# A change to a kernel

A Trainium2 kernel in raw Bass. Each change is traced through the code before it is run; then its result is given, and at the end why.

## The inputs

From the reference program:

~~~python
kernel_name = 'mk_metaformer_d4_conv_nhwc384_r4_c60a18'
~~~

The reference program's inputs, by name, type and shape:

~~~text
x: float32 [16, 16, 16, 96]
L0_conv_Wqkv: float32 [96, 288]
L0_conv_bqkv: float32 [288]
L0_conv_Wm: float32 [96, 96]
L0_conv_bm: float32 [96]
L0_conv_rel_table: float32 [49, 3]
L0_ffn_W1: float32 [384, 96]
L0_ffn_b1: float32 [384]
L0_ffn_W2: float32 [96, 384]
L0_ffn_b2: float32 [96]
L1_conv_w_qkv: float32 [96, 288]
L1_conv_w_out: float32 [96, 96]
L1_conv_b_out: float32 [96]
L1_ffn_gate_w: float32 [96, 4]
L1_ffn_gate_b: float32 [4]
L1_ffn_w1: float32 [4, 96, 384]
L1_ffn_b1: float32 [4, 384]
L1_ffn_w2: float32 [4, 384, 96]
L1_ffn_b2: float32 [4, 96]
L2_conv_w_pw1: float32 [96, 192]
L2_conv_star_scale: float32 [1]
L2_conv_star_bias: float32 [1]
L2_conv_w1: float32 [2, 8, 24, 24]
L2_conv_b1: float32 [2, 8, 24]
L2_conv_w2: float32 [2, 8, 24, 24]
L2_conv_b2: float32 [2, 8, 24]
L2_conv_w_pw2: float32 [192, 96]
L2_ffn_gate_w: float32 [96, 4]
L2_ffn_gate_b: float32 [4]
L2_ffn_w1: float32 [4, 96, 384]
L2_ffn_b1: float32 [4, 384]
L2_ffn_w2: float32 [4, 384, 96]
L2_ffn_b2: float32 [4, 96]
L3_conv_pwconv1_w: float32 [96, 192]
L3_conv_act1_scale: float32 [1]
L3_conv_act1_bias: float32 [1]
L3_conv_fc1_w: float32 [96, 24]
L3_conv_mlp_scale: float32 [1]
L3_conv_mlp_bias: float32 [1]
L3_conv_fc2_w: float32 [24, 768]
L3_conv_complex_weights: float32 [14, 8, 4, 2]
L3_conv_pwconv2_w: float32 [192, 96]
L3_ffn_gate_w: float32 [96, 4]
L3_ffn_gate_b: float32 [4]
L3_ffn_w1: float32 [4, 96, 384]
L3_ffn_b1: float32 [4, 384]
L3_ffn_w2: float32 [4, 384, 96]
L3_ffn_b2: float32 [4, 96]
~~~

## The kernel

This version passes the check below. Parts that the changes do not touch are left out, as marked.

~~~python
import numpy as np
import concourse.bass as bass
from concourse import mybir
from contextlib import ExitStack
F32 = mybir.dt.float32
F32R = mybir.dt.float32r
ALU = mybir.AluOpType
ACT = mybir.ActivationFunctionType
AX = mybir.AxisListType
P = 128
IMGS, HW, C = 16, 16, 96
TOK = IMGS * HW * HW
TILES = TOK // P
GT = 4
GROUPS = TILES // GT
GTOK = GT * P
HEADS, DH = 3, 32
QSCALE = DH ** -0.5
HID, EXP = 384, 4
CH = HID // P
CK = EXP * CH
MED = 192
WF = HW // 2 + 1
FR = HW * WF
# ... lines 25 to 35 left out
def program(nc, a, out):
    ctx = ExitStack()
    with ctx:
        def sb(name, shape, dt=F32):
            return ctx.enter_context(nc.sbuf_tensor(name, shape, dt))
        def sem(name):
            return ctx.enter_context(nc.semaphore(name))
        PS = ctx.enter_context(nc.psum_tensor("PS", [P, 8, 512], F32))
        def bank(i, n=512, rows=P):
            return PS[0:rows, i, 0:n]
        TB = bank(7, 512, C)
# ... lines 47 to 59 left out
        XH = [sb(f"XH{i}", [P, GTOK], F32R) for i in range(2)]
        XL = [sb(f"XL{i}", [P, GTOK], F32R) for i in range(2)]
# ... lines 62 to 107 left out
        XS = [[XH[0][:], FHL[:, 0:GTOK], FHL[:, GTOK:2 * GTOK]], [XH[1][:], FHL[:, 2 * GTOK:3 * GTOK], X4[:]]]
# ... lines 109 to 126 left out
        FDFT = sb("FDFT", [P, 2, 2 * FR])
# ... lines 128 to 133 left out
        BL, BK, BR = 8, 24, 32
        BW = [sb(f"BW{i}", [P, BL // 2, P]) for i in range(2)]
        BB = [sb(f"BB{i}", [P, BL // 2]) for i in range(2)]
        hflat = [H[i][:, :, :].rearrange("p a b -> p (a b)") for i in range(2)]
        WID = (2 * P, MED)
        R, HH = ([hflat[0][:, o:o + GT * w].rearrange("p (t m) -> p t m", t=GT) for w in WID] for o in (0, 1024))
        XP = [hflat[0][:, o:o + 1152].rearrange("p (q i f) -> p q i f", q=4, i=2) for o in (2048, 3200)]
        O1 = hflat[0][:, 4352:4352 + 1152].rearrange("p (q n) -> p q n", q=4)
        Z = hflat[1][:, 4608:4608 + 1152].rearrange("p (q n) -> p q n", q=4)
# ... lines 143 to 155 left out
        RB = sb("RB", [112, FR])
        CW = sb("CW", [NF, 3 * FR])
        CWS = sb("CWS", [P, 3 * FR], F32R)
# ... lines 159 to 180 left out
        xu = [sem(f"x_updated{i}") for i in range(8)]
# ... lines 182 to 186 left out
            sem(n) for n in ("ft_pe", "fh_a", "fl_v", "fu_pe", "y1_a", "ab_v", "gm1_v", "gm2_v", "g1_pe", "g2_pe"))
        qs1_v, qs2_v = sem("qs1_v"), sem("qs2_v")
        fst_v, fag_p, fxn_p = (sem(n) for n in ("fst_v", "fag_p", "fxn_p"))
        cl_v, ge_a, fd_pe, y2_v = (sem(n) for n in ("cl_v", "ge_a", "fd_pe", "y2_v"))
        up_pe, gelu_a, dn_pe, gate_v, gexp_p, comb_v = (
            sem(n) for n in ("up_pe", "gelu_a", "dn_pe", "gate_v", "gexp_p", "comb_v"))
        part_v, row_d = sem("part_v"), sem("row_d")
        low_d = [sem(f"low_d{i}") for i in range(2)]
        h_pe, r_a, sq_a, h_v, dft_pe, xf_a, m1_pe, o1_a, m2_pe, z_a = (
            sem(n) for n in ("h_pe", "r_a", "sq_a", "h_v", "dft_pe", "xf_a", "m1_pe", "o1_a", "m2_pe", "z_a"))
        c_v, zx_p, o_v, pp_pe, ps_a, id_pe = (sem(n) for n in ("c_v", "zx_p", "o_v", "pp_pe", "ps_a", "id_pe"))
        cw_pe, cw_a, w_pe, prod_v, y_p, pool_v, f1_pe, rt_a, rt_v, f2_pe, rt_pe, rt_x, le_a = (
            sem(n) for n in ("cw_pe", "cw_a", "w_pe", "prod_v", "y_p", "pool_v", "f1_pe", "rt_a", "rt_v", "f2_pe",
                             "rt_pe", "rt_x", "le_a"))
        cw_v, rt_h, sq_v = sem("cw_v"), sem("rt_h"), sem("sq_v")
        stored, rt_m, gb_p, pad_v = (sem(n) for n in ("stored", "rt_m", "gb_p", "pad_v"))
        block = ctx.enter_context(nc.Block())
        EW, MW = (4, 14, 18), 8
# ... lines 205 to 211 stand in the diff
            return X[:, ds(g * (GT * C), GT * C)]
        def walk(eng, body, first, lo, hi, last):
            for g in range(first, lo):
                body(g, g % 2)
            with eng.Fori(0, (hi + 1 - lo) // 2) as pair:
                body(2 * pair + lo, lo % 2)
                body(2 * pair + (lo + 1), 1 - lo % 2)
            for g in range(hi + 1, last + 1):
                body(g, g % 2)
        def has(g, n, least=0, most=GROUPS - 1):
            return not isinstance(g, int) or least <= g + n <= most
        def after(eng, s, value):
            if not (isinstance(value, int) and value <= 0):
                eng.wait_ge(s, value)
        def attention_walk(eng, body):
# ... lines 227 to 234 stand in the diff
            return EPS[phase + 1] if isinstance(n, int) and n >= GROUPS else EPS[phase]
        @block.sync
        def _(sp):
            with nc.allow_non_contiguous_dma(reason="small weights"):
                n = TILES // 4
                for i in range(4):
                    sp.dma_start(X[:, i * n * C:(i + 1) * n * C].rearrange("p (i c) -> p i c", c=C),
                                 a["x"][i * n * P:(i + 1) * n * P, :].rearrange("(i p) c -> p i c", p=P))\
                      .then_inc(xin if i else x_first, 16)
                sp.dma_start(w1raw[:], a["L0_ffn_W1"].rearrange("(c p) i -> p c i", p=P)).then_inc(wffn, 16)
                sp.dma_start(w2raw[:], a["L0_ffn_W2"]).then_inc(wffn, 16)
                sp.dma_start(b1c[:], a["L0_ffn_b1"].rearrange("(c p) -> p c", p=P)).then_inc(wffn, 16)
                sp.dma_start(b2bc[:], a["L0_ffn_b2"].partition_broadcast(P)).then_inc(wffn, 16)
                def expert_rows(i):
                    sp.wait_ge(split_v, (4, EW[0] + 2, EW[1] + 2)[i])
                    sp.dma_start(raw[0:C, :].rearrange("c (e h) -> c e h", e=EXP),
                                 a[f"L{i + 1}_ffn_w1"].rearrange("e c h -> c e h")).then_inc(wm_s, 16)
                def low_rows(i):
# ... lines 253 to 259 left out
                def stack(e, g):
                    p = g % 2
                    sp.wait_ge(lo_v, 8 * (2 + 2 * e) + g + 1)
                    for j in range(3):
                        if j > 0:
                            sp.dma_start(XS[p][j][0:C].bitcast(F32), XH[p][0:C, :].bitcast(F32)).then_inc(low_d[p], 16)
                        sp.dma_start(XS[p][j][C:P].bitcast(F32), XL[p][j * 32:j * 32 + 32, :].bitcast(F32)).then_inc(low_d[p], 16)
                expert_rows(0)
                for _ in range(1):
# ... lines 269 to 296 left out
                    for l in range(2):
                        w, b = a[f"L2_conv_w{l + 1}"], a[f"L2_conv_b{l + 1}"]
                        for k in range(2):
                            for r in range(2):
# ... lines 301 to 304 left out
                                sp.dma_start(BB[l][64 * r + BR * k:64 * r + BR * k + BK, :],
# ... lines 306 to 317 left out
                for g in range(2, GROUPS):
                    stack(0, g)
                low_rows(2)
                for e in range(1, 3):
                    for g in range(GROUPS):
                        stack(e, g)
            for g in range(GROUPS):
                sp.wait_ge(xu[7], g + 1)
                sp.dma_start(out[g * GTOK:(g + 1) * GTOK, :].rearrange("(i p) c -> p i c", p=P),
                             X[:, g * GT * C:(g + 1) * GT * C].rearrange("p (i c) -> p i c", c=C)).then_inc(stored, 16)
            sp.wait_ge(stored, 16 * GROUPS)
        @block.gpsimd
        def _(pool):
# ... lines 331 to 356 left out
            def prep(phase, k, n):
                x = xg(n - GROUPS if isinstance(n, int) and n >= GROUPS else n)
                normalise(8 * k + n, eps_of(phase, n), GT, st_v, ag_p, x, XN[:], tp_pe, xn_p)
            def attention(phase, k):
                def body(g, p):
                    if has(g, 3, 2, PREPS[phase]):
                        prep(phase, k, g + 3)
                attention_walk(pool, body)
            def moe(phase, k, e):
                def body(g, p):
# ... lines 367 to 372 left out
                    if has(g, 0):
# ... lines 374 to 384 left out
                        pool.tensor_tensor(x, x, GB[:, :, 0, :], ALU.add).then_inc(xu[phase], 1)
                moe_walk(pool, body)
            def mixer2(g, p):
                if has(g, 0):
                    for j in range(4):
                        pool.wait_ge(z_a, 4 * g + j + 1)
                        after(pool, o_v, 4 * g)
                        pool.tensor_tensor(ZX[:, j, :], Z[:, j, :], XP[p][:, j, :, :].rearrange("p i f -> p (i f)"), ALU.add)\
# ... lines 393 to 402 left out
                if has(g, 3, 2, PREPS[6]):
                    prep(6, 5, g + 3)
            prep(0, 0, 0)
            prep(0, 0, 1)
            for i in range(2):
                ins = pool.memset(PA[i], 0.0)
            ins.then_inc(ms_p, 1)
            for i in range(2):
                pool.memset(BW[i][:], 0.0)
                pool.memset(BB[i][:], 0.0)
            pool.memset(PO[0][:], 0.0)
            pool.memset(PWr[0][:], 0.0).then_inc(ms_p, 1)
            pool.memset(PF[:], 0.0).then_inc(ms_p, 1)
            attention(0, 0)
            for q in range(FG):
                normalise(q, EPS_T, FT, fst_v, fag_p, X[:, q * FT * C:(q + 1) * FT * C], FX, ft_pe, fxn_p)
            prep(2, 1, 0)
            prep(2, 1, 1)
# ... lines 421 to 427 stand in the diff
        @block.scalar
        def _(act):
            with nc.allow_non_contiguous_dma(reason="small weights"):
                act.dma_start(ident[:], a["k_ident"]).then_inc(watt, 16)
                act.dma_start(raw[0:C, 0:3 * C], a["L0_conv_Wqkv"]).then_inc(watt, 16)
                act.wait_ge(ms_v, 1)
                act.dma_start(raw[C:C + 1, 0:3 * C], a["L0_conv_bqkv"].rearrange("(a n) -> a n", a=1)).then_inc(watt, 16)
                act.dma_start(EH, a["k_onehot"]).then_inc(watt, 16)
                act.dma_start(rel[:], a["L0_conv_rel_table"]).then_inc(watt, 16)
                act.dma_start(bm0[:], a["k_bm0"]).then_inc(watt, 16)
                act.dma_start(bm1[:], a["k_bm1"]).then_inc(watt, 16)
                act.dma_start(raw[0:C, 3 * C:6 * C], a["L1_conv_w_qkv"]).then_inc(watt, 16)
                act.dma_start(WM[0][0:C, :], a["L0_conv_Wm"]).then_inc(watt, 16)
                act.dma_start(WM[0][C:C + 1, :], a["L0_conv_bm"].rearrange("(a n) -> a n", a=1)).then_inc(watt, 16)
                act.dma_start(WM[1][0:C, :], a["L1_conv_w_out"]).then_inc(watt, 16)
                act.dma_start(WM[1][C:C + 1, :], a["L1_conv_b_out"].rearrange("(a n) -> a n", a=1)).then_inc(watt, 16)
            def prep_hi(m, p):
                act.wait_ge(tp_pe, m + 1)
                after(act, xt_used, m - 1)
                act.activation(XH[p][0:C, :], TB, ACT.Copy).then_inc(hi_a, 1)
            def ffn_hi(q):
                act.wait_ge(ft_pe, q + 1)
                act.activation(FH[0:C, :].rearrange("p (u n) -> p u n", u=2), PS[0:C, FT_BANKS[min(q, 1)], 0:3 * P], ACT.Copy)\
                   .then_inc(fh_a, 1)
            def attention(phase, ka):
                bs = 32 if ka == 0 else 64
                def body(g, p):
                    n, m = 8 * ka + g, 8 * ka + g
                    if ka == 0 and isinstance(g, int) and g == GROUPS - 1:
                        ffn_hi(0)
                    if has(g, 1) and ka == 1:
# ... lines 459 to 461 left out
                        S = PS[rows, 3:6, :].rearrange("p h (t j) -> p h t j", t=GT)[:, :, :, rows]
                        act.activation(SC[rows, :, :, 0:bs], S, ACT.Copy).then_inc(sc_a, 1)
                    if has(g, 0) and ka == 1:
                        after(act, pv_pe, n)
                        for h in range(2):
                            act.wait_ge(ptp_pe, 3 * g + h + 1)
                            act.activation(PT[:, h, :], bank(h), ACT.Copy).then_inc(pt_a, 1)
# ... lines 469 to 471 left out
                    if has(g, 0):
                        act.wait_ge(pv_pe, n + 1)
                        after(act, wo_pe, n)
                        act.activation(OT[0:C, :], bank(6, 512, C), ACT.Copy).then_inc(ot_a, 1)
                    if has(g, 2):
                        act.wait_ge(q_pe, n + 3)
                        after(act, s_pe, n + 2)
                        act.activation(qT[0:C, :], bank(0, 512, C), ACT.Copy, scale=QSCALE).then_inc(q_a, 1)
                        act.wait_ge(k_pe, n + 3)
                        for h in range(HEADS):
                            rows = slice(h * DH, (h + 1) * DH)
                            ins = act.activation(kT[rows, h, :], PS[rows, 1, :], ACT.Copy)
# ... lines 484 to 487 left out
                    if has(g, 1):
                        act.wait_ge(xt_used, m + 2)
                        act.activation(V[:].rearrange("p t c -> p (t c)"), bank(2, GT * C), ACT.Copy).then_inc(v_a, 1)
                    if has(g, 3, 2, PREPS[phase]):
                        prep_hi(m + 3, 1 - p)
                attention_walk(act, body)
# ... lines 494 to 496 left out
            for q in range(-1, FG):
                if 0 <= q + 1 < FG:
                    for j in range(6):
# ... lines 500 to 502 left out
                        act.activation(Y1[(q + 1) % 2][:, c, u * 3 * P:(u + 1) * 3 * P], bank(j % 3, 3 * P), ACT.Identity,
                                       bias=b1c[:, c:c + 1]).then_inc(y1_a, 1)
# ... lines 505 to 513 left out
            attention(2, 1)
            def moe(phase, k, e):
                def gelus(b, p, lo, hi):
                    for c in range(lo, hi):
                        act.wait_ge(up_pe, CK * b + c + 1)
                        after(act, dn_pe, 4 * b - 4)
                        act.activation(H[p][:, c, :], bank(c % 4), ACT.Gelu, bias=B1[e][:, c:c + 1]).then_inc(gelu_a, 1)
                def body(g, p):
                    if has(g, 2, 2, PREPS[phase]):
                        prep_hi(8 * k + g + 2, p)
                    if has(g, 1):
                        gelus(8 * e + g + 1, 1 - p, 0, CK)
                moe_walk(act, body)
            def mix_relu(kc, k, g):
                s = 8 * kc + g + 1
                after(act, h_v, 2 * s)
                act.wait_ge(h_pe, s + 1)
                for i in range(2):
# ... lines 532 to 538 stand in the diff
                        act.activation(R[kc][:, ts, :], R[kc][:, ts, :], ACT.Square).then_inc(sq_a, 1)
            def mix_spectrum(kc, g, p):
                s = 8 * kc + g + 1
                for n, j in enumerate(BY_IMAGE):
                    c, i = j // 2, j % 2
                    act.wait_ge(dft_pe, 4 * s + n + 1)
                    if kc == 0:
                        after(act, zx_p, 4 * g)
                    else:
                        after(act, prod_v, 12 * g)
                    if kc == 0:
                        for h in range(2):
                            for r in range(2):
                                ins = act.activation(XP[1 - p][64 * r:64 * r + 64, 2 * c + h, i, :],
                                                     PS[64 * h:64 * h + 64, DB[kc][j], r * FR:(r + 1) * FR], ACT.Copy)
                        ins.then_inc(xf_a, 1)
                    else:
                        act.activation(XF[1 - p][:, c, :, i, :],
                                       bank(DB[kc][j], 2 * FR, C).rearrange("p (r f) -> p r f", r=2), ACT.Copy).then_inc(xf_a, 1)
            def mix_out(kc, g):
                s = 8 * kc + g
                for i in range(2):
                    act.wait_ge(pp_pe, 2 * s + i + 1)
# ... lines 562 to 588 stand in the diff
                act.activation(hr[:], TB[0:24, 0:2], ACT.Relu, scale=1.0 / (HW * HW)).then_inc(rt_a, 1)
                act.wait_ge(rt_a, 2 * i + 1)
                act.activation(hq[:], hr[:], ACT.Square).then_inc(rt_a, 1)
            def routing_exp(i):
                act.wait_ge(rt_v, 5 * i + 3)
                act.activation(le[:], lg[:], ACT.Exp).then_inc(le_a, 1)
            def routing_hi(i, p):
                act.wait_ge(rt_pe, i + 1)
                after(act, w_pe, 4 * (i - 1))
                for row in (0, 64):
                    ins = act.activation(RT[p][row:row + NF, :, :].rearrange("p q c -> p (q c)"),
                                         TB[0:NF, 128:128 + 4 * C], ACT.Copy)
                ins.then_inc(rt_h, 1)
            for j in range(3):
                act.wait_ge(cw_pe, j + 1)
                act.activation(CW[:, j * FR:(j + 1) * FR], bank(j, FR, NF), ACT.Copy,
                               scale=-1.0 if j == 1 else 1.0).then_inc(cw_a, 1)
            for i in range(2):
# ... lines 607 to 609 left out
            def mixer3(g, p):
                if has(g, 1):
                    mix_relu(1, 5, g)
# ... lines 613 to 618 left out
                if has(g, 0):
                    mix_out(1, g)
# ... lines 621 to 623 left out
            mixer_walk(act, mixer3)
            moe(7, 6, 2)
        @block.vector
        def _(dve):
# ... lines 628 to 634 left out
            def prep_stats(m, n, prev, this):
                if isinstance(n, int) and n >= GROUPS:
                    dve.wait_ge(this, n - GROUPS + 1)
                    n = n - GROUPS
# ... lines 639 to 646 left out
            def prep_lo(m, p, pool=None):
                dve.wait_ge(hi_a, m + 1)
                dve.tensor_tensor(XL[p][0:C, :], TB, XH[p][0:C, :].bitcast(F32), ALU.subtract).then_inc(lo_v, 1)
# ... lines 650 to 659 left out
            def ffn_lo(q):
                dve.wait_ge(fh_a, q + 1)
                dve.tensor_tensor(FL[0:C, :].rearrange("p (u n) -> p u n", u=2), PS[0:C, FT_BANKS[min(q, 1)], 0:3 * P],
# ... lines 663 to 668 left out
            def attention(phase, ka, prev):
                bs = 32 if ka == 0 else 64
                scv = SC[:, :, :, 0:bs].rearrange("p h t j -> p (h t) j")
                upd = xu[phase]
                def body(g, p):
# ... lines 674 to 677 left out
                    if has(g, 1) and ka == 0:
                        dve.wait_ge(s_pe, n + 2)
                        after(dve, tr_v, g + 1)
                        for q in range(P // bs):
                            rows = slice(q * bs, (q + 1) * bs)
                            S = PS[rows, 3:6, :].rearrange("p h (t j) -> p h t j", t=GT)[:, :, :, rows]
# ... lines 684 to 686 left out
                    if has(g, 1) and ka == 1:
# ... lines 688 to 690 left out
                        S = PS[rows, 3:6, :].rearrange("p h (t j) -> p h t j", t=GT)[:, :, :, rows]
                        dve.tensor_copy(SC[rows, :, :, 0:bs], S).then_inc(sc_r, 1)
                    if has(g, 0) and ka == 1:
                        dve.wait_ge(ptp_pe, 3 * g + 3)
                        after(dve, pv_pe, n)
                        dve.tensor_copy(PT[:, 2, :], bank(2)).then_inc(pt_v, 1)
# ... lines 697 to 730 left out
                    if ka == 0 and isinstance(g, int) and g == GROUPS - 1:
                        for j in range(6):
                            first_max(0, j)
                    if has(g, 0):
                        dve.wait_ge(wo_pe, n + 1)
                        dve.tensor_tensor(xg(g), xg(g), bank(6, GT * C), ALU.add).then_inc(upd, 1)
                    if ka == 0 and isinstance(g, int):
                        if g == 5:
                            dve.wait_ge(xn_p, 8)
                            dve.wait_ge(xu[0], 2)
# ... lines 741 to 749 left out
                attention_walk(dve, body)
            prep_stats(0, 0, (x_first, 16), None)
            for i in range(2):
                dve.memset(XH[i][C:P, :].bitcast(F32), 0.0)
                dve.memset(XL[i][C:P, :].bitcast(F32), 0.0)
# ... lines 755 to 758 left out
            for i in range(2):
                ins = dve.memset(XH[i][C:C + 1, :].bitcast(F32), 1.0)
# ... lines 761 to 771 left out
            bp = bank(0, 16 * HEADS).rearrange("p (j h) -> p h j", h=HEADS)
# ... lines 773 to 781 left out
            dve.tensor_copy(w1t[:], bank(1, HID, C)).then_inc(wt_v, 1)
            dve.wait_ge(wt_pe, 2)
            dve.tensor_copy(w2t[:], bank(2, CH * C).rearrange("p (c o) -> p c o", c=CH)).then_inc(wt_v, 1)
# ... lines 785 to 791 left out
            dve.tensor_scalar(gmean[:, 0:FG], bank(3, FG), 1.0 / (gs1 * C), None, ALU.mult)
            dve.tensor_scalar(gmean[:, 8:8 + FG], bank(4, FG), 1.0 / (gs2 * HID), None, ALU.mult).then_inc(wt_v, 1)
# ... lines 794 to 813 left out
            def zero_rows(e, buffers):
                dve.wait_ge(dn_pe, 4 * GROUPS * (e + 1))
# ... lines 816 to 830 left out
            dve.wait_ge(xu[0], GROUPS)
            dve.wait_ge(ms_p, 6)
            def second_scale(r):
                dve.wait_ge(g2_pe, 2 * r + 2)
                dve.tensor_scalar(qe[:, 1:2], PS[:, 7, 384:385], QEPS, None, ALU.add).then_inc(qs2_v, 1)
# ... lines 836 to 841 left out
            for q in range(-1, FG + 1):
                r, first, output = q - 1, 0 <= q + 1 < FG, 0 <= q < FG
                for j in range(6):
                    if 0 < q + 1 < FG:
                        first_max(q + 1, j)
                    if r >= 0 and j == 2:
                        dve.wait_ge(g2_pe, 2 * r + 1)
                        dve.tensor_reduce(gmx[:, 1:2], PS[0:1, 7, 256:256 + P], AX.X, ALU.max).then_inc(gm2_v, 1)
# ... lines 850 to 854 left out
                if r >= 0:
# ... lines 856 to 858 left out
                    dve.scalar_tensor_tensor(x6(r), Y2[:], qs[:, 1:2], x6(r), ALU.mult, ALU.add).then_inc(xu[1], 1)
                if q + 3 < FG:
                    ffn_stats(q + 3)
                if first:
                    dve.wait_ge(g1_pe, 2 * (q + 1) + 1)
                    dve.tensor_reduce(gmx[:, 0:1], PS[0:1, 7, 0:P], AX.X, ALU.max).then_inc(gm1_v, 1)
                    dve.wait_ge(g1_pe, 2 * (q + 1) + 2)
                    dve.tensor_scalar(qe[:, 0:1], PS[:, 7, P:P + 1], QEPS, None, ALU.add).then_inc(qs1_v, 1)
# ... lines 867 to 878 left out
                if output:
                    after(dve, xu[1], q)
                    for u in range(2):
                        dve.wait_ge(fd_pe, 2 * q + u + 1)
                        dve.tensor_tensor(Y2[:, 3 * u:3 * u + 3, :], bank(3 + u, 3 * C).rearrange("p (t c) -> p t c", t=3),
# ... lines 884 to 886 left out
                if FG - 2 <= q < FG:
                    dve.wait_ge(fxn_p, FG)
                    prep_stats(8 + q - (FG - 2), q - (FG - 2), (xu[1], 2), None)
            for i in range(2):
                prep_lo(8 + i, i)
            attention(2, 1, (xu[1], FG))
            def gating_head(b, m, b_layer):
                dve.wait_ge(xt_used, m + 1)
                dve.tensor_tensor(gs[:], bank(6, GT * 2 * EXP).rearrange("p (t e) -> p t e", t=GT),
# ... lines 896 to 929 left out
            def combine(b, g, t):
                dve.wait_ge(dn_pe, 4 * b + t + 1)
                for e in range(EXP):
                    if e > 0:
                        dve.wait_ge(part_v, 3 * (4 * b + t) + e)
                    ins = dve.scalar_tensor_tensor(xt(g, t), bank(4 + t % 2)[:, e * C:(e + 1) * C], G[:, t, e:e + 1],
# ... lines 936 to 939 left out
            def moe(phase, k, e, pool_next=False):
                def body(g, p):
# ... lines 942 to 944 left out
                    if has(g, 3, 2, PREPS[phase]):
                        prep_stats(m + 3, g + 3, xu[phase - 1], xu[phase])
                    if has(g, 2, 2, PREPS[phase]):
                        prep_lo(m + 2, p, g + 2 - GROUPS if pool_next and isinstance(g, int) and g + 2 >= GROUPS else None)
# ... lines 949 to 952 left out
                moe_walk(dve, body)
            moe(3, 2, 0)
            def mix_h(kc, g):
                s = 8 * kc + g + 1
                after(dve, dft_pe, 4 * s)
                for i in range(2):
                    ts = slice(2 * i, 2 * i + 2)
                    if kc == 0:
                        dve.wait_ge(r_a, 2 * s + i + 1)
                        dve.tensor_tensor(R[kc][:, ts, :], R[kc][:, ts, :], R[kc][:, ts, :], ALU.mult).then_inc(sq_v, 1)
                        dve.wait_ge(sq_v, 2 * s + i + 1)
                    else:
                        dve.wait_ge(sq_a, 2 * g + 2 + i + 1)
                    dve.tensor_scalar(HH[kc][:, ts, :], R[kc][:, ts, :], SBc[kc][:, 0:1], SBc[kc][:, 1:2], ALU.mult, ALU.add)\
                       .then_inc(h_v, 1)
            def mix_x(kc, g, upd):
                dve.wait_ge(id_pe, 8 * kc + g + 1)
                dve.tensor_tensor(xg(g), xg(g), bank(IB[kc], GT * C), ALU.add).then_inc(upd, 1)
            def mixer2(g, p):
                m = 24 + g
                prep = has(g, 2, 2, PREPS[4])
                if has(g, 1):
                    mix_h(0, g)
                if has(g, 0):
                    after(dve, pp_pe, 2 * g)
                    for j in range(4):
                        c, h = j // 2, j % 2
                        dve.wait_ge(z_a, 4 * g + j + 1)
                        dve.tensor_scalar(CL[:, j, :], Z[:, j, :], LAMBDA, -LAMBDA, ALU.min, ALU.max).then_inc(c_v, 1)
                        dve.wait_ge(c_v, 4 * g + j + 1)
                        dve.wait_ge(zx_p, 4 * g + j + 1)
                        for r in range(2):
                            ins = dve.tensor_tensor(OU[64 * h:64 * h + 64, c, :, r * FR:(r + 1) * FR],
# ... lines 986 to 1001 stand in the diff
                dve.tensor_scalar(hh[:], hq[:], msb[:, 0:1], msb[:, 1:2], ALU.mult, ALU.add).then_inc(rt_v, 1)
                dve.wait_ge(f2_pe, i + 1)
                L = TB[:, 16:16 + 4 * NF].rearrange("p (f c i) -> p f c i", f=NF, c=2)
                dve.tensor_reduce(lmx[:], L.rearrange("p f c i -> p c i f"), AX.X, ALU.max).then_inc(rt_v, 1)
                dve.wait_ge(rt_v, 5 * i + 2)
                dve.tensor_tensor(lg[:], L, lmx[:].unsqueeze(1).to_broadcast([C, NF, 2, 2]), ALU.subtract).then_inc(rt_v, 1)
                dve.wait_ge(le_a, i + 1)
                dve.tensor_reduce(lsum[:], le[:].rearrange("p f c i -> p c i f"), AX.X, ALU.add).then_inc(rt_v, 1)
                dve.wait_ge(rt_v, 5 * i + 4)
                dve.reciprocal(lrc[:], lsum[:]).then_inc(rt_v, 1)
                dve.wait_ge(rt_v, 5 * i + 5)
                after(dve, rt_pe, i)
                dve.tensor_tensor(RTm[:].rearrange("p c i f -> p f c i"), le[:],
                                  lrc[:].unsqueeze(1).to_broadcast([C, NF, 2, 2]), ALU.mult).then_inc(rt_m, 1)
            def routing_out(i, p):
                dve.wait_ge(rt_h, i + 1)
                dve.tensor_tensor(RT[p][32:32 + NF, :, :].rearrange("p q c -> p (q c)"), TB[0:NF, 128:128 + 4 * C],
                                  RT[p][0:NF, :, :].rearrange("p q c -> p (q c)").bitcast(F32), ALU.subtract).then_inc(rt_x, 1)
# ... lines 1020 to 1028 left out
            def mixer3(g, p):
# ... lines 1030 to 1033 left out
                if has(g, 1):
                    mix_h(1, g)
                if has(g, 0):
                    for n, j in enumerate(BY_IMAGE):
# ... lines 1038 to 1040 left out
                        W = bank(j, 3 * FR, C).rearrange("p (r f) -> p r f", r=3)
# ... lines 1042 to 1044 left out
                        dve.tensor_tensor(MA[:, j, :, :], XF[p][:, c, :, i, :], W[:, 0:1, :].to_broadcast([C, 2, FR]), ALU.mult)\
# ... lines 1046 to 1050 left out
                if has(g, 3, 2, PREPS[6]):
                    prep_stats(m + 3, g + 3, xu[5], xu[6])
                if has(g, 2, 2):
                    routing(g + 2)
                if has(g, 0):
                    mix_x(1, g, xu[6])
# ... lines 1057 to 1059 left out
            mixer_walk(dve, mixer3)
            moe(7, 6, 2)
        @block.tensor
        def _(pe):
            def three(o, wh, wl, xh, xl):
                pe.matmul(o, wh, xh, start=True, stop=False)
                pe.matmul(o, wh, xl, start=False, stop=False)
                return pe.matmul(o, wl, xh, start=False, stop=True)
# ... lines 1068 to 1078 left out
            def weight_sums():
                pe.wait_ge(wt_v, 3)
                pe.matmul(PS[:, 3, 0:FG], onesf[0:C, :], gsum[0:C, 0:FG], start=True, stop=True)
                pe.matmul(PS[:, 4, 0:FG], onesf[:], gsum2[:, 0:FG], start=True, stop=True).then_inc(wt_pe, 1)
                pe.wait_ge(wt_v, 5)
            def ffn_turn(q):
                pe.wait_ge(fxn_p, q + 1)
                after(pe, fl_v, q)
                for t in range(FT):
                    ins = pe.transpose(PS[0:C, FT_BANKS[min(q, 1)].start + t // 3, (t % 3) * P:(t % 3 + 1) * P], FX[:, t, :], ident[:])
                ins.then_inc(ft_pe, 1)
            def ffn_up(q, j):
# ... lines 1091 to 1095 left out
                pe.matmul(bank(j % 3, 3 * P), w, FH[:, us], start=True, stop=False)
                pe.matmul(bank(j % 3, 3 * P), w, FL[:, us], start=False, stop=True).then_inc(fu_pe, 1)
            def attention(phase, ka):
                wh, wl = WAh[ka], WAl[ka]
                def body(g, p):
                    n, m = 8 * ka + g, 8 * ka + g
                    more = has(g, 1)
                    if ka == 0 and isinstance(g, int) and g == GROUPS - 1:
                        pe.wait_ge(q_a, GROUPS)
                        pe.wait_ge(k_a, GROUPS)
# ... lines 1106 to 1108 left out
                    if more:
                        pe.wait_ge(q_a, n + 2)
                        pe.wait_ge(k_a, n + 2)
                        for t in range(GT):
                            for h in range(HEADS):
                                ts = slice(t * P, (t + 1) * P)
                                ins = pe.matmul(PS[:, 3 + h, ts], qT[:, ts], kT[:, h, ts], start=True, stop=True)
                        ins.then_inc(s_pe, 1)
                    if has(g, 0) and ka == 1:
# ... lines 1118 to 1120 left out
                        for h in range(HEADS):
                            for t in range(GT):
                                ins = pe.transpose(PS[:, h, t * P:(t + 1) * P], PF[:, h, t, :], ident[:])
                            ins.then_inc(ptp_pe, 1)
                    if has(g, 0):
# ... lines 1126 to 1131 left out
                        after(pe, xu[phase], g)
                        for t in range(GT):
                            for h in range(HEADS):
                                rows = slice(h * DH, (h + 1) * DH)
                                o = PS[rows, 6, t * P:(t + 1) * P]
# ... lines 1137 to 1140 left out
                    if has(g, 2):
                        xh, xl = XH[p], XL[p]
                        pe.wait_ge(lo_v, m + 3)
                        three(bank(0, 512, C), wh[:, 0:C], wl[:, 0:C], xh[:], xl[:]).then_inc(q_pe, 1)
                        three(bank(1, 512, C), wh[:, C:2 * C], wl[:, C:2 * C], xh[:], xl[:]).then_inc(k_pe, 1)
                    if ka == 0 and isinstance(g, int) and g == -2:
                        weight_sums()
                    if more:
                        xh, xl = XH[1 - p], XL[1 - p]
                        for t in range(GT):
                            ts = slice(t * P, (t + 1) * P)
                            ins = three(PS[:, 2, t * C:(t + 1) * C], xh[:, ts], xl[:, ts], wh[:, 2 * C:], wl[:, 2 * C:])
# ... lines 1153 to 1155 left out
                    if ka == 0 and isinstance(g, int) and g == GROUPS - 1:
# ... lines 1157 to 1159 left out
                    if has(g, 0):
                        pe.wait_ge(ot_a, n + 1)
                        for t in range(GT):
                            ins = pe.matmul(PS[:, 6, t * C:(t + 1) * C], OT[:, t * P:(t + 1) * P], WM[ka][:],
                                            start=True, stop=True)
                        ins.then_inc(wo_pe, 1)
                attention_walk(pe, body)
            pe.wait_ge(watt, 16 * 12)
            prep_turn(0)
            for j in range(16):
                ins = pe.matmul(PS[:, 0, j * HEADS:(j + 1) * HEADS], EH[:, j, :], rel[:], start=True, stop=True)
# ... lines 1171 to 1173 left out
            for c in range(CH):
                ins = pe.transpose(PS[0:C, 1, c * P:(c + 1) * P], w1raw[:, c, :], ident[:])
            ins.then_inc(wt_pe, 1)
            for c in range(CH):
                ins = pe.transpose(PS[:, 2, c * C:(c + 1) * C], w2raw[:, c * P:(c + 1) * P], ident[0:C, 0:C])
# ... lines 1179 to 1185 left out
            pe.wait_ge(xu[0], GROUPS)
            def down(lo, hi):
                for t in range(lo, hi):
                    for c in range(CH):
                        ins = pe.matmul(PS[:, 3 + t // 3, (t % 3) * C:(t % 3 + 1) * C], YH[:, c, t * P:(t + 1) * P],
                                        W2B[:, c, :], start=c == 0, stop=c == CH - 1)
                return ins
            def second_max(r):
                pe.wait_ge(gm2_v, 2 * r + 1)
                pe.wait_ge(qs1_v, 3 * min(r + 1, FG - 1) + 1)
                pe.transpose(PS[0:1, 7, 256:256 + P], am1[:, 1:2], ident[:]).then_inc(g2_pe, 1)
            def second_scale(r):
                pe.wait_ge(gm2_v, 2 * r + 2)
                pe.matmul(PS[:, 7, 384:385], onesf[0:1, :], gmx[:, 1:2], start=True, stop=True).then_inc(g2_pe, 1)
            for q in range(-1, FG + 1):
# ... lines 1201 to 1210 left out
                if 0 <= q + 1 < FG:
                    pe.wait_ge(gm1_v, 2 * (q + 1) + 1)
                    after(pe, qs2_v, 3 * (q - 1) + 1)
                    pe.transpose(PS[0:1, 7, 0:P], am1[:, 0:1], ident[:]).then_inc(g1_pe, 1)
# ... lines 1215 to 1218 left out
                if 0 <= q + 1 < FG:
                    pe.wait_ge(gm1_v, 2 * (q + 1) + 2)
                    pe.matmul(PS[:, 7, P:P + 1], onesf[0:1, :], gmx[:, 0:1], start=True, stop=True).then_inc(g1_pe, 1)
# ... lines 1222 to 1228 left out
            def moe(phase, k, e, busy):
                def up(b, p, lo, hi):
                    for c in range(lo, hi):
                        if isinstance(b, int) and b == 8 * e and c == busy:
                            pe.wait_ge(xu[phase - 1], GROUPS)
# ... lines 1234 to 1236 left out
                        pe.matmul(bank(c % 4), M1h[e][:, cs], XS[p][j], start=True, stop=False)
                        pe.matmul(bank(c % 4), M1l[e][:, cs], XS[p][k], start=False, stop=False)
                    for c in range(lo, hi):
                        rows, cs = slice(c % 3 * 32, c % 3 * 32 + 32), slice(c * P, (c + 1) * P)
                        pe.matmul(bank(c % 4), M1h[e][rows, cs], XL[p][rows, :], start=False, stop=True).then_inc(up_pe, 1)
                def gate(b, p):
                    after(pe, gate_v, NGV * b - NGV + 1)
                    for t in range(GT):
                        ts, o = slice(t * P, (t + 1) * P), 2 * t * EXP
                        pe.matmul(PS[:, 6, o:o + 2 * EXP], XH[p][0:C, ts], GW[e][0:C], start=True, stop=False)
                        ins = pe.matmul(PS[:, 6, o:o + EXP], XL[p][0:C, ts], GW[e][0:C, 0:EXP], start=False, stop=True)
                    ins.then_inc(xt_used, 1)
                def down(b, g, p, t):
                    Y = bank(4 + t % 2, EXP * C)
# ... lines 1251 to 1260 left out
                def body(g, p):
# ... lines 1262 to 1265 left out
                        pe.wait_ge(lo_v, m + 2)
                        pe.wait_ge(low_d[1 - p], 40 * (b + 1 - (1 - p)) + 80)
                    for t in range(GT):
                        if has(g, 1) and t % 2 == 0:
                            up(b + 1, 1 - p, 3 * t, 3 * t + 3)
                            up(b + 1, 1 - p, 3 * t + 3, 3 * t + 6)
                        if has(g, 0):
                            down(b, g, p, t)
                    if has(g, 1):
                        if isinstance(g, int) and g == -1:
                            pe.wait_ge(xu[phase - 1], GROUPS)
                        gate(b + 1, 1 - p)
                pe.wait_ge(row_d, 96 * (e + 1))
                moe_walk(pe, body)
            pe.wait_ge(split_v, 8)
            moe(3, 2, 0, 6)
            def mix_h(kc, k, g, p):
                m = 8 * k + g
# ... lines 1284 to 1290 stand in the diff
                ins.then_inc(xt_used, 1)
            def mix_dft(kc, g):
                s = 8 * kc + g + 1
# ... lines 1294 to 1301 stand in the diff
                        w = WID[kc] // 2
                        ins = pe.matmul(bank(DB[kc][j], 2 * FR, w), HH[kc][:, 2 * i + kk, c * w:(c + 1) * w], FDFT[:, kk, :],
                                        start=kk == 0, stop=kk == 1)
                    ins.then_inc(dft_pe, 1)
            def mix_channels(kc, g):
                if isinstance(g, int) and g == 0:
                    pe.wait_ge(pad_v, kc + 1)
                for i in range(2):
                    if kc == 1:
                        pe.wait_ge(y_p, 4 * g + 2 * i + 2)
                    for n in range(3):
                        for c in range(2):
                            ins = pe.matmul(PS[0:C, PB[kc][i], n * C:(n + 1) * C], OU[:, c, i, n * C:(n + 1) * C],
                                            PO[kc][:, c, :], start=c == 0, stop=c == 1)
                    ins.then_inc(pp_pe, 1)
            def mix_tokens(kc, g):
                s = 8 * kc + g
                pe.wait_ge(ps_a, 2 * s + 2)
                for kk in range(2):
                    o = bank(IB[kc], GT * C).rearrange("p (i k c) -> p k i c", i=2, k=2)[:, kk]
                    for n in range(3):
                        ins = pe.matmul(o, GDFT[:, n, kk * P:(kk + 1) * P], PSs[:, :, n * C:(n + 1) * C],
                                        start=n == 0, stop=n == 2)
                ins.then_inc(id_pe, 1)
# ... lines 1326 to 1353 stand in the diff
            cwv = cwx[:].rearrange("p (f r) -> p f r", r=2)
            for j in range(3):
                pe.matmul(bank(j, FR, NF), cwv[:, :, min(j, 1)], RB[:], start=True, stop=True).then_inc(cw_pe, 1)
            def route_in(i, p):
                pe.wait_ge(pool_v, i + 1)
                pe.matmul(TB[0:24, 0:2], fc1[:], pl[:, p, :], start=True, stop=True).then_inc(f1_pe, 1)
            def route_logits(i):
                pe.wait_ge(rt_v, 5 * i + 1)
                for f in range(NF):
                    for c in range(2):
                        n = 16 + (f * 2 + c) * 2
                        w = f * MED + c * C
                        ins = pe.matmul(TB[:, n:n + 2], fc2[:, w:w + C], hh[:], start=True, stop=True)
                ins.then_inc(f2_pe, 1)
            def route_turn(i):
                pe.wait_ge(rt_m, i + 1)
                for q in range(4):
                    ins = pe.transpose(TB[0:NF, 128 + q * C:128 + (q + 1) * C], RTm[:, q // 2, q % 2, :], ident[0:C, 0:C])
# ... lines 1372 to 1378 left out
            def mixer3(g, p):
                if has(g, 0):
                    pe.wait_ge(xf_a, 32 + 4 * g + 4)
                if has(g, 1):
                    mix_h(1, 5, g, p)
                if has(g, 0):
                    pe.wait_ge(rt_x, g + 1)
                    pe.wait_ge(xf_a, 32 + 4 * g + 4)
                    for j in BY_IMAGE:
                        if j == 2:
                            after(pe, ps_a, 16 + 2 * g)
                        if j == 3:
                            after(pe, xu[6], g)
                        pe.matmul(bank(j, 3 * FR, C), RT[p][:, j, :], CWS[:], start=True, stop=True).then_inc(w_pe, 1)
                if has(g, 2, 2, PREPS[6]):
                    prep_turn(40 + g + 2, False, (rt_x, g + 2 if has(g, 2, 2, 8) else GROUPS))
# ... lines 1395 to 1398 left out
                if has(g, 0):
                    mix_channels(1, g)
                if has(g, 2, 2):
                    route_logits(g + 2)
                if has(g, 0):
                    mix_tokens(1, g)
                if has(g, 2, 2):
                    route_turn(g + 2)
            mixer_walk(pe, mixer3)
            pe.wait_ge(split_v, 22)
            moe(7, 6, 2, IB[1])
def shape_constants():
# ... lines 1411 to 1423 left out
    ky, kx = np.divmod(np.arange(FR), WF)
    th = 2 * np.pi * ((h[:, None] * ky[None] + w[:, None] * kx[None]) % HW) / HW
    fwd = np.concatenate([np.cos(th), -np.sin(th)], 1) / HW
    k["k_dft"] = fwd.reshape(2, P, 2 * FR).transpose(1, 0, 2)
# ... lines 1428 to 1457 left out
~~~

## The check

Each version is built for the chip and then run in the instruction-level simulator with its race detector on. The run must end, and the outputs must be finite and agree with the reference within bounds. A version can fail by a data race, a semaphore race, a deadlock, NaN or inf, wrong values, a read of memory that it has not written, or a refusal by the build. The simulator fills memory that was never written with NaN and refuses most reads of bytes that still belong to an earlier tile. The race detector takes semaphore waits and drains, with what follows from them, as order. Queue order serves between TensorE's matmuls and transposes, except in the row-tile case below; on another engine it does not order a compute instruction's write after an earlier compute instruction's read, whatever the distance. It also counts as data races, when nothing orders them, two engines on one PSUM bank and 32-partition quadrant, reads included; two matmuls from different row tiles of one tiling mode into one bank and quadrant; and two Pool instructions in which different Q7 cores both read or both write the same 16 partitions, the cores being counted from each operand's start partition. A wait on an engine's compute instruction covers its earlier compute instructions. Most reads of SBUF or PSUM bytes last written under another tensor's name are refused, padding included.

## Change 1, to the kernel above

~~~diff
--- before.py
+++ after.py
@@ -205,7 +205,8 @@
         NGV = 13
         NWFFT = 4 + 2 + 4 + 5 + 2 * (8 + 4) + 5
         BY_IMAGE = (0, 2, 1, 3)
-        DB, PB, IB = ((3, 5, 4, 6), (6, 5, 4, 0)), ((0, 1), (2, 1)), (2, 3)
+        DB, PB, IB = ((0, 4, 6, 5), (6, 5, 4, 0)), ((5, 1), (2, 1)), (3, 3)
+        HB, B1B, B2B = ((1, 2), (4, 5)), (3, 0, 6, 4), (0, 6, 2, 1)
         def xt(g, t):
             return X[:, ds(g * (GT * C) + t * C, C)]
         def xg(g):
@@ -227,8 +228,8 @@
             walk(eng, body, -2, 1, 4, GROUPS - 1)
         def moe_walk(eng, body):
             walk(eng, body, -1, 1, 4, GROUPS - 1)
-        def mixer_walk(eng, body):
-            walk(eng, body, -1, 1, 4, GROUPS - 1)
+        def mixer_walk(eng, body, last=GROUPS - 1):
+            walk(eng, body, -1, 1, 4, last)
         PREPS = {0: 7, 2: 9, 3: 9, 4: 9, 5: 9, 6: 9, 7: 7}
         EPS = {0: EPS_C, 2: EPS_C, 3: EPS_T, 4: EPS_C, 5: EPS_T, 6: EPS_C, 7: EPS_T}
         def eps_of(phase, n):
@@ -421,7 +422,7 @@
             attention(2, 1)
             pool.wait_ge(wmoe, 16 * 15)
             moe(3, 2, 0)
-            mixer_walk(pool, mixer2)
+            mixer_walk(pool, mixer2, GROUPS)
             moe(5, 4, 1)
             mixer_walk(pool, mixer3)
             moe(7, 6, 2)
@@ -532,7 +533,7 @@
                     if i == 1:
                         act.wait_ge(xt_used, 8 * k + g + 2)
                     ts = slice(2 * i, 2 * i + 2)
-                    act.activation(R[kc][:, ts, :], bank(4 + i, 2 * WID[kc]).rearrange("p (t m) -> p t m", t=2), ACT.Relu)\
+                    act.activation(R[kc][:, ts, :], bank(HB[kc][i], 2 * WID[kc]).rearrange("p (t m) -> p t m", t=2), ACT.Relu)\
                        .then_inc(r_a, 1)
                     if kc == 1:
                         act.wait_ge(r_a, 2 * s + i + 1)
@@ -562,27 +563,26 @@
                     after(act, id_pe, s)
                     act.activation(PSs[0:C, i, :], bank(PB[kc][i], 3 * C, C), ACT.Copy).then_inc(ps_a, 1)
             def mixer2(g, p):
+                if has(g, 1):
+                    mix_relu(0, 3, g)
                 if has(g, 0):
                     for j in range(4):
                         act.wait_ge(m1_pe, 4 * g + j + 1)
                         after(act, m2_pe, 4 * g)
-                        act.activation(O1[:, j, :], bank(j, 2 * FR), ACT.Relu, bias=BB[0][:, j:j + 1]).then_inc(o1_a, 1)
-                if has(g, 1):
-                    mix_relu(0, 3, g)
+                        act.activation(O1[:, j, :], bank(B1B[j], 2 * FR), ACT.Relu, bias=BB[0][:, j:j + 1]).then_inc(o1_a, 1)
+                if has(g, -1):
+                    mix_out(0, g - 1)
                 if has(g, 0):
                     for j in range(4):
                         act.wait_ge(m2_pe, 4 * g + j + 1)
                         after(act, o_v, 4 * g)
-                        act.activation(Z[:, j, :], bank((6, 0, 1, 2)[j], 2 * FR), ACT.Identity, bias=BB[1][:, j:j + 1])\
-                           .then_inc(z_a, 1)
+                        act.activation(Z[:, j, :], bank(B2B[j], 2 * FR), ACT.Identity, bias=BB[1][:, j:j + 1]).then_inc(z_a, 1)
                 if has(g, 1):
                     mix_spectrum(0, g, p)
                 if has(g, 2, 2, PREPS[4]):
                     prep_hi(24 + g + 2, p)
-                if has(g, 0):
-                    mix_out(0, g)
             moe(3, 2, 0)
-            mixer_walk(act, mixer2)
+            mixer_walk(act, mixer2, GROUPS)
             moe(5, 4, 1)
             def routing_relu(i):
                 act.wait_ge(f1_pe, i + 1)
@@ -986,16 +986,16 @@
                                                     ZX[64 * r:64 * r + 64, j, :].rearrange("p (i f) -> p i f", i=2),
                                                     CL[64 * r:64 * r + 64, j, :].rearrange("p (i f) -> p i f", i=2), ALU.subtract)
                         ins.then_inc(o_v, 1)
+                if has(g, -1):
+                    mix_x(0, g - 1, xu[4])
                 if prep:
                     prep_lo(m + 2, p)
                 if has(g, 3, 2, PREPS[4]):
                     prep_stats(m + 3, g + 3, xu[3], xu[4])
-                if has(g, 0):
-                    mix_x(0, g, xu[4])
                 if isinstance(g, int) and g == 5:
                     expert_weights(2)
             zero_rows(0, [PSs])
-            mixer_walk(dve, mixer2)
+            mixer_walk(dve, mixer2, GROUPS)
             moe(5, 4, 1, pool_next=True)
             def routing(i):
                 dve.wait_ge(rt_a, 2 * i + 2)
@@ -1284,7 +1284,7 @@
                 pe.wait_ge(lo_v, m + 2)
                 for t in range(GT):
                     ts = slice(t * P, (t + 1) * P)
-                    ins = three(PS[:, 4 + t // 2, (t % 2) * WID[kc]:(t % 2 + 1) * WID[kc]], XH[1 - p][0:C, ts], XL[1 - p][0:C, ts],
+                    ins = three(PS[:, HB[kc][t // 2], (t % 2) * WID[kc]:(t % 2 + 1) * WID[kc]], XH[1 - p][0:C, ts], XL[1 - p][0:C, ts],
                                 PWh[kc][:], PWl[kc][:])
                     if t == 1:
                         ins.then_inc(h_pe, 1)
@@ -1294,8 +1294,8 @@
                 for j in BY_IMAGE:
                     c, i = j // 2, j % 2
                     pe.wait_ge(h_v, 2 * s + i + 1)
-                    if kc == 0 and j == 3:
-                        after(pe, z_a, 4 * g + 1)
+                    if kc == 0 and DB[0][j] in B2B[0:2]:
+                        after(pe, z_a, 4 * g + 1 + B2B.index(DB[0][j]))
                     if kc == 1 and j == 3:
                         after(pe, prod_v, 12 * g + 3)
                     for kk in range(2):
@@ -1326,28 +1326,35 @@
             def block_mlp(w, src, banks, done, g=0):
                 for j in range(4):
                     if banks[j] == IB[0] and w == 0:
-                        after(pe, xu[4], g)
+                        after(pe, xu[4], g - 1)
                     pe.matmul(bank(banks[j], 2 * FR), BW[w][:, j, :], src[:, j], start=True, stop=True).then_inc(done, 1)
             def mixer2(g, p):
+                if has(g, 1):
+                    after(pe, z_a, 4 * g)
+                    mix_h(0, 3, g, p)
                 if has(g, 0):
                     pe.wait_ge(xf_a, 4 * g + 4)
-                    block_mlp(0, XP[p].rearrange("p q i f -> p q (i f)"), (0, 1, 2, 3), m1_pe, g)
-                if has(g, 1):
-                    mix_h(0, 3, g, p)
+                    block_mlp(0, XP[p].rearrange("p q i f -> p q (i f)"), B1B, m1_pe, g)
+                if has(g, -1):
+                    if has(g, 1):
+                        pe.wait_ge(r_a, 2 * (g + 1) + 1)
+                    pe.wait_ge(o_v, 4 * g)
+                    mix_channels(0, g - 1)
                 if has(g, 0):
+                    if has(g, 1):
+                        pe.wait_ge(r_a, 2 * (g + 1) + 2)
+                    after(pe, ps_a, 2 * g)
                     pe.wait_ge(o1_a, 4 * g + 4)
-                    block_mlp(1, O1, (6, 0, 1, 2), m2_pe)
+                    block_mlp(1, O1, B2B, m2_pe)
+                if has(g, -1):
+                    mix_tokens(0, g - 1)
                 if has(g, 1):
                     mix_dft(0, g)
                 if has(g, 2, 2, PREPS[4]):
                     prep_turn(24 + g + 2)
-                if has(g, 0):
-                    pe.wait_ge(o_v, 4 * g + 4)
-                    mix_channels(0, g)
-                    mix_tokens(0, g)
             pe.wait_ge(xu[3], GROUPS)
             pe.wait_ge(split_v, 14)
-            mixer_walk(pe, mixer2)
+            mixer_walk(pe, mixer2, GROUPS)
             pe.wait_ge(split_v, 18)
             moe(5, 4, 1, IB[0])
             pe.wait_ge(xu[5], GROUPS)
~~~

### Trace

1. Hunks in order.
 - Constants: DB[0]=(0,4,6,5), PB[0]=(5,1), IB=(3,3); new HB, B1B=(3,0,6,4), B2B=(0,6,2,1).
 - `mixer_walk` gains `last`; mixer2 runs to `GROUPS` (g=8) on Pool, ACT, DVE and PE.
 - ACT `mix_relu` reads `HB`.
 - ACT mixer2: relu first, then O1, `mix_out(0, g-1)`, Z, spectrum, `prep_hi`.
 - DVE mixer2: `mix_x(0, g-1, xu[4])` after the `o_v` loop.
 - PE `mix_h` uses `HB`; `mix_dft` waits `z_a` for banks 0 and 6.
 - PE `block_mlp` waits `xu[4]` to g-1; PE mixer2 is reordered, channels and tokens running one trip late.

2. Trips. -1 and 0 are unrolled, `Fori` gives pairs (1,2) and (3,4), then 5, 6, 7, 8. In the loop every `has` is true, and g-1 is 0..3, legal. At g=8 `has(8,0)` and `has(8,1)` are false, `has(8,-1)` is true, and the prep guards (10 and 11 against 9) are false. So trip 8 runs only `mix_channels(0,7)`, `mix_out(0,7)`, `mix_tokens(0,7)` and `mix_x(0,7)`. Pool does nothing printed there.

3. Does the reorder deadlock? PE trip 0: `mix_h` for group 1, MLP1 on `xf_a` 4, then `r_a` 4. ACT trip 0 starts with relu of group 1, needing `h_v` 2 from DVE trip -1. PE MLP2 waits `o1_a` 4, already reachable, then dft waits `h_v` 3 and 4 from DVE trip 0's first call. Trip 3: PE channels wait `o_v` 12 (DVE trip 2) and `r_a` 9 (ACT relu of trip 3); ACT `mix_out(2)` waits `pp_pe` 5, 6; DVE's `after(dve, pp_pe, 6)` is met by that same channels call; `mix_x(2)` waits `id_pe` 3, issued after `ps_a` 6. No cycle appears in the printed waits.

4. Banks 1 and 2. `mix_h` of trip g follows `after(pe, z_a, 4 * g)`, so both MLP2 results of trip g-1 have been read. Bank 1 then passes to `mix_channels` behind `r_a` 2(g+1)+1, then to MLP2 j=3 behind `after(pe, ps_a, 2 * g)`. Bank 2 passes to MLP2 j=2 behind `r_a` 2(g+1)+2. In trip 7 there is no `mix_h`; bank 1's former reader is Z of trip 6, and `o_v` 28 follows `z_a` 28. In trip 8 `o_v` 32 does the same for trip 7's Z.

5. Banks 0, 6, 4, 5. MLP1 writes 0, 6, 4 after `xf_a` 4g+4, which covers all four spectrum reads. MLP2 writes 0 and 6 after `o1_a` 4g+4. The dft writes 0 after `z_a` 4g+1 and 6 after `z_a` 4g+2 (`B2B.index` 0 and 1). Bank 4 is clear from `o1_a`, bank 5 from `ps_a` 2g. The channels' write to bank 5 follows `xf_a` of the same trip; in trip 8 the last bank 5 spectrum is `xf_a` 32, waited in trip 7.

6. Bank 3 in ordinary trips. MLP1 j=0 writes it behind `after(pe, xu[4], g - 1)`, that is, after `mix_x(g-2)` has read the previous token result. Trip 4: `xu[4]` >= 3 means groups 0..2 read. `mix_tokens(g-1)` rewrites bank 3 after `o1_a` 4g+4, so ACT's read is finished. Closed for trips 0 to 7.

7. Bank 3 in trip 8. MLP1 does not run there, so its `xu[4]` wait does not either. PE trip 7 left `mix_tokens(0,6)` in bank 3, raising `id_pe` to 7; DVE reads it in `mix_x(0,6)`: `dve.tensor_tensor(xg(g), xg(g), bank(IB[kc], GT * C), ALU.add).then_inc(upd, 1)`, raising `xu[4]` to 7. PE trip 8 writes bank 3 again in `mix_tokens(0,7)`. What makes PE wait for that read? Its waits are `o_v` 32, then `ps_a` 16.

8. Does `o_v` 32 cover the read? In DVE trip 7 the `o_v` increments come from the j loop, and the diff places `mix_x(0, g - 1, xu[4])` after it. So `o_v` 32 is raised before `mix_x(0,6)` is issued. A wait on it covers earlier DVE instructions only.

9. Does `ps_a` 16 cover it through ACT? `mix_out(0,7)` waits `pp_pe` 15 and 16 and `id_pe` 7, all PE signals. ACT trip 7 waits `m1_pe`, `m2_pe`, `o_v` 28 and `tp_pe`, plus `id_pe` for `mix_out(0,6)`. None follows `mix_x(0,6)`. `id_pe` 7 says only that the token matmuls of group 6 are written.

10. Could the prep chain supply the order? PE trip 7 runs `prep_turn(33)`, whose body is left out. The only DVE work it could usefully need is statistics 33 (DVE trip 6) and the release of TB by `prep_lo(32)` (DVE trip 6). Both precede `mix_x(0,6)` in trip 7. `prep_lo(33)` comes after it, but needs this very `prep_turn` through `hi_a`, so it cannot be what PE waits for. No printed order exists.

11. The former order had `mix_tokens(0,g)` follow a same-trip MLP1 with `after(pe, xu[4], g)` for the shared bank; moving tokens to an extra trip dropped that wait for the last group. The Trainium skill's page on PSUM says that two engines touching one bank and quadrant at once collide, with no arbitration. Here TensorE writes all four quadrants while VectorE reads them.

12. Remaining places. OU is rewritten only behind `after(dve, pp_pe, 2 * g)`, now satisfied by the channels of the same trip. PSs is rewritten behind `id_pe` s. XP[1-p] is rewritten behind `zx_p` 4g, whose chain follows MLP1's read. The following `moe(5, 4, 1, IB[0])` waits `xu[4]` at c=3, bank 3, matching the new IB. Mixer3 keeps (4,5), its DB, PB and bank 3 unchanged.

13. Weighing: no deadlock, bad operand or unwritten read was found. The one fault is the unordered write of bank 3 by `mix_tokens(0,7)` against the DVE read in `mix_x(0,6)`. It exists on every schedule as missing order, though in timing the read usually finishes first. The forecast is a data race reported on PSUM bank 3 in the last trip of mixer2.

Verdict before the run: it fails with a data race (chance of passing: 7 in 100).

### Result

The version failed with a data race.

~~~text
PsumBankConflict: PSUM bank conflict (core 0): PE WRITE(PS) and the earlier DVE READ(PS) both use PSUM bank 3, partitions 0-31, and nothing orders them: the earlier instruction is DVE instruction #989 and engine PE is only synchronized with DVE instructions through #988.
Prior Instruction I-6280 : DVE TensorTensor wait:S[id_pe]>=7 out=[dt.float32@X_set+2304:[[3072, 128], [1, 384]]] in=[dt.float32@X_set+2304:[[3072, 128], [1, 384]], dt.float32@PS_set+1536:[[4096, 128], [1, 384]]] op=AluOpType.add  update:S[x_updated4]++1
Current Instruction I-10874 :  PE Matmult wait:S[ps_a]>=16 out=[dt.float32@PS_set+1536:[[4096, 128], [192, 2], [1, 96]]] in=[dt.float32@H1_set+3456:[[6144, 128], [288, 2], [1, 96]], dt.float32@GDFT_set:[[768, 128], [1, 128]]] start_tensor_calc=True stop_tensor_calc=False tile_size=(128, 128) tile_position=(0, 0) 
~~~

## Trying a fix

Step 7 found it, and steps 8 to 10 ruled out other order. The later instruction is the PE matmul of `mix_tokens(0, 7)`, with `ps_a` 16. The earlier is DVE #989, `mix_x(0, 6)`, with `id_pe` 7. PE knows DVE through #988 only, so it needs `xu[4]` at 7.

~~~diff
--- before.py
+++ after.py
@@ -1348,4 +1348,5 @@
                     block_mlp(1, O1, B2B, m2_pe)
                 if has(g, -1):
+                    after(pe, xu[4], g - 1)
                     mix_tokens(0, g - 1)
                 if has(g, 1):
~~~

In trip 8 PE now waits for `xu[4]` at 7, raised by the reading instruction itself. That read needs only `id_pe` 7 from PE trip 7, so no cycle arises. In trips 1 to 7 MLP1 has already waited for the same count. The uncounted increment, from `mix_x(0, g - 1)`, follows these token matmuls and so the wait. The remaining risk is a second fault in the hand-over to `moe(5, 4, 1, IB[0])`, partly in left-out lines. Chance of passing: 87 in 100.

The patched version passed the check.

The run confirms that the added `after(pe, xu[4], g - 1)` closes the fault and exposes no other; the patched version was not run on a chip. It cures the fault and gives up no part of the change: in trips 1 to 7 the wait repeats MLP1's. "needs only `id_pe` 7" is too narrow: the read also stands behind DVE trip 7's `o_v` loop, whose `z_a` waits reach 32, which PE trip 7 serves.

## Why change 1 failed

A wait on an engine's compute instruction covers its earlier compute instructions, by the check's rule, so a count raised before the read cannot release the bank; only one raised by the read or after it can. Before the change, `mix_tokens(0, g)` wrote bank 2 behind the same trip's first MLP, which had waited `after(pe, xu[4], g)`. A chip would be exposed too: the Trainium skill's PSUM page says such a pair is not arbitrated and raises an error. Whether they would meet in time is not run.

The trace in hindsight. The forecast was right. Steps 7 and 8 decided it, and they hold. Step 9's list of ACT's waits in trip 7 leaves out `pp_pe` 13 and 14 in `mix_out(0, 6)` and `xt_used` 32 in `prep_hi(33)`; both are PE signals, so its conclusion stands. Step 10 rests partly on the left-out body of `prep_turn`; the result settles that doubt, since the message finds no order from the read to PE. The patched version's pass agrees with step 3 that no deadlock stood behind the race. Step 13's "in timing the read usually finishes first" is a guess, not run.

To carry over. When a software-pipelined stage is moved into an extra last trip, list the waits held by the stages that this trip skips, and check that each PSUM bank or SBUF buffer that the remaining stage rewrites is still ordered after its last reader.
